# A change to a kernel

A Trainium2 kernel in Tile for eight cores. Each change is traced through the code before it is run; then its result is given, and at the end why.

## The inputs

From the reference program:

~~~python
kernel_name = 'mk_vit_tower_postln_d1_tok_img1024_r4_55f55a'
~~~

The reference program's inputs, by name, type and shape, before any split over the cores:

~~~text
x: bfloat16 [64, 3, 96, 96]
L0_tok_W: bfloat16 [256, 768]
L0_tok_b: bfloat16 [256]
L0_tok_cls_token: bfloat16 [1, 1, 256]
L0_tok_pos_embed: bfloat16 [1, 37, 256]
L0_attn_gamma: bfloat16 [256]
L0_attn_W_qkv: bfloat16 [256, 1536]
L0_attn_b_qkv: bfloat16 [1536]
L0_attn_W_a: bfloat16 [256, 1024]
L0_attn_b_a: bfloat16 [1024]
L0_attn_W_out: bfloat16 [512, 256]
L0_attn_b_out: bfloat16 [256]
L0_ffn_phi_w: bfloat16 [2048, 256]
L0_ffn_phi_b: bfloat16 [2048]
L0_ffn_expert_w: bfloat16 [64, 256, 256]
L0_ffn_expert_b: bfloat16 [64, 256]
~~~

## The kernel

This version passes the check below.

~~~python
import numpy as np
import ml_dtypes
import concourse.bass as bass
from concourse import mybir
from concourse.libnrt import ArmIdentity
from concourse.replica_groups import get_dma_mask_from_physical
BF = mybir.dt.bfloat16
F32 = mybir.dt.float32
U32 = mybir.dt.uint32
ACT = mybir.ActivationFunctionType
ALU = mybir.AluOpType
AX = mybir.AxisListType
ENG = mybir.EngineType
_C8 = ("core_a", "core_b", "hbm")
GROUPS = [list(range(8))]
TOK = 296
G0 = [0, 111, 222]
GN = [111, 111, 74]
NBLK = 19
PI = float(np.pi)
SINS = 6.28314
I32 = mybir.dt.int32
SHARE = {
    "h1Tb": "xh", "kraw": "ab",     "LN0": "wqkv", "LN1": "wa", "LN2": "phi", "h1Ta": "xl",
    "D": "sq", "ht": "gs", "ZZ": "ab", "mx": "ab", "rn": "m2", "iv": "mg", "gp": "pp", "ac": "sg",
    "junk": "x3c", "h1l": "wT", "qs": "sq", "sp_": "xT", "at": "xr", "X0": "x3", "X1": "xT", "u0": "xr", "u1": "xrc", "lnp": "m2", "h1": "wt",
}
def input_shard_spec():
    return {
        "x": (_C8, None, None, None),
        "L0_ffn_expert_w": (_C8, None, None),
        "L0_ffn_expert_b": (_C8, None),
    }
def _table():
    t = np.zeros((128, 544), np.float32)
    t[:, 0:128] = np.eye(128)
    q = np.arange(128)
    t[:, 128:256] = (q[:, None] % 32) == (q[None, :] % 32)
    for n in range(4):
        t[n, 256 + 32 * n : 256 + 32 * n + 32] = 1.0
    j = np.arange(111)
    t[:111, 384:495] = (j[:, None] // 37 == j[None, :] // 37) & (j[:, None] <= j[None, :])
    t[:, 495:532] = ((np.arange(37) + 2) % 4)[None, :] / 4.0
    return t.astype(ml_dtypes.bfloat16)
def kernel(tc, ins, outs):
    nc = tc.nc
    pe, act, dve, pool, sp = nc.tensor, nc.scalar, nc.vector, nc.gpsimd, nc.sync
    x = ins["x"]
    out = outs[0]
    tab_d = nc.inline_tensor(_table(), name="ctab")
    with (
        tc.sbuf_pool(name="sb", bufs=1) as sb,
        tc.psum_pool(name="ps", bufs=1) as psp,
    ):
        def S(name, shape, dt=F32):
            return sb.tile(shape, dt, name=name, tag=SHARE.get(name, name))
        ring, tags = [0], ["A", "B", "C"]
        def P2(dt=F32, tag=None):
            n = 512 if dt == F32 else 1024
            if tag is None:
                tag = tags[ring[0] % len(tags)]
                ring[0] += 1
            return psp.tile([128, 2, n], dt, name="p" + tag, tag="p" + tag)
        h1T = S("h1T", [128, 2, TOK], BF)
        hall = [S("hall%d" % i, [128, 2, 8, n], BF) for i, n in enumerate((111, 185))]
        Yt = [S("Yt%d" % i, [128, 256], BF) for i in range(2)]
        Yall = [S("Yall%d" % i, [128, 8, 256], BF) for i in range(2)]
        ob = [S("ob%d" % g, [GN[g], 256], BF) for g in range(3)]
        oall = [S("oall%d" % g, [GN[g], 7, 256], BF) for g in range(3)]
        for o in oall:
            nc.gpsimd.memset(o[:], 0.0)
        hallD = [nc.dram_tensor("hall_tok%d" % i, (8, n, 256), BF, kind="Internal").ap() for i, n in enumerate((111, 185))]
        with tc.collective(
            replica_groups=GROUPS,
            shared_outs=hallD + [o[:] for o in hall + Yall + oall],
            sems=9,
        ) as cc:
            _body(tc, nc, pe, act, dve, pool, sp, x, ins, out, tab_d, S, P2, cc,
                  h1T, hall, hallD, Yt, Yall, ob, oall, tags, ring)
def _body(tc, nc, pe, act, dve, pool, sp, x, ins, out, tab_d, S, P2, cc,
          h1T, hall, hallD, Yt, Yall, ob, oall, tags, ring):
    x3 = S("x3", [96, 1536], BF)
    x3c = S("x3c", [48, 1536], BF)
    xv = x.rearrange("b c (n q) w -> c b n (q w)", q=16)
    wt = S("wt", [128, 2, 768], BF)
    vec = S("vec", [40, 256], BF)
    vb = S("vb", [18, 128], BF)
    tab = S("tab", [128, 544], BF)
    wa = S("wa", [128, 2, 1024], BF)
    wqkv = S("wqkv", [128, 2, 1536], BF)
    wout = S("wout", [128, 4, 256], BF)
    phi = S("phi", [128, 16, 256], BF)
    phio = S("phio", [128, 2, 256], BF)
    ew = S("ew", [128, 8, 2, 256], BF)
    ba = S("ba", [128, 1024], BF)
    bqkv = S("bqkv", [128, 1536], BF)
    bout = S("bout", [128, 256], BF)
    phib = S("phib", [128, 2048], BF)
    phic = S("phic", [128, 2, 256], BF)
    bcol = S("bcol", [128, 2], BF)
    eb = S("eb", [128, 2, 256], BF)
    nb = S("nb", [128, TOK], BF)
    d1 = S("d1", [128, 4, TOK])
    onesf = S("onesf", [128, 128])
    onesb = S("onesb", [128, TOK], BF)
    smask = S("smask", [128, 592], BF)
    cb = S("cb", [128, 8])
    sind = S("sind", [128, 5], BF)
    def rows(ap):
        return ap.rearrange("(k p) f -> p k f", p=128)
    def row(ap):
        return ap.rearrange("(o f) -> o f", o=1)
    dve.memset(onesb[:], 1.0)
    dve.memset(ba[:], 0.0)
    dve.memset(bqkv[:], 0.0)
    for t in (bout, phib, eb):
        pool.memset(t[:], 0.0)
    phi_w, phi_b = ins["L0_ffn_phi_w"], ins["L0_ffn_phi_b"]
    sp.dma_start(out=x3[0:48, :], in_=xv[0])
    act.dma_start(out=x3[48:96, :], in_=xv[1])
    sp.dma_start(out=x3c[:], in_=xv[2])
    act.dma_start(out=tab[:, 0:128], in_=tab_d[:, 0:128])
    sp.dma_start(out=wt[:], in_=rows(ins["L0_tok_W"]))
    act.dma_start(out=vec[0:37, :], in_=ins["L0_tok_pos_embed"][0])
    act.dma_start(out=vec[37:38, :], in_=ins["L0_tok_cls_token"][0])
    sp.dma_start(out=vec[38:39, :], in_=row(ins["L0_tok_b"]))
    sp.dma_start(out=vec[39:40, :], in_=row(ins["L0_attn_gamma"]))
    sp.dma_start(out=phi[:, 0:8], in_=rows(phi_w[0:1024, :]))
    sp.dma_start(out=wa[:], in_=rows(ins["L0_attn_W_a"]))
    sp.dma_start(out=ba[0:1, :], in_=row(ins["L0_attn_b_a"]))
    sp.dma_start(out=ba[32:33, :], in_=row(ins["L0_attn_b_a"]))
    sp.dma_start(out=wqkv[:], in_=rows(ins["L0_attn_W_qkv"]))
    sp.dma_start(out=bqkv[0:1, :], in_=row(ins["L0_attn_b_qkv"]))
    sp.dma_start(out=phi[:, 8:16], in_=rows(phi_w[1024:2048, :]))
    sp.dma_start(out=vb[0:16, :], in_=phi_b.rearrange("(r f) -> r f", f=128))
    sp.dma_start(out=tab[:, 128:544], in_=tab_d[:, 128:544])
    sp.dma_start(out=wout[:], in_=rows(ins["L0_attn_W_out"]))
    sp.dma_start(out=bout[0:1, :], in_=row(ins["L0_attn_b_out"]))
    pid = sp.partition_id()
    sp.dma_start(out=phio[:], in_=rows(phi_w[bass.ds(pid * 256, 256), :]))
    sp.dma_start(out=bcol[:], in_=phi_b[bass.ds(pid * 256, 256)].rearrange("(j p) -> p j", p=128))
    sp.dma_start(out=vb[16:18, :], in_=phi_b[bass.ds(pid * 256, 256)].rearrange("(r f) -> r f", f=128))
    sp.dma_start(out=phib[0:1, :], in_=row(phi_b))
    sp.dma_start(out=ew[:], in_=ins["L0_ffn_expert_w"].rearrange("n (k p) h -> p n k h", p=128))
    sp.dma_start(out=eb[0:4, :, :], in_=ins["L0_ffn_expert_b"].rearrange("(i n) h -> n i h", n=4))
    ident = tab[:, 0:128]
    p32 = tab[:, 128:256]
    ind4 = tab[:, 256:384]
    mask = tab[0:111, 384:495]
    identf = S("identf", [128, 128])
    dve.memset(onesf[:], 1.0)
    for j, val in enumerate((
        np.log(16.0) + 10 * np.log(2.0), 1e-18, 1e-5 * 2.0**-30, -15 * np.log(2.0),
        -32.5 * SINS, -np.log(16.0) - 10 * np.log(2.0),
    )):
        dve.memset(cb[:, j : j + 1], float(val))
    dve.memset(smask[:], 1.0)
    dve.memset(smask[:].rearrange("p (b n) -> p b n", n=37)[:, :, 0:1], 0.0)
    dve.memset(nb[:], 0.0)
    dve.memset(sind[:], 1.0)
    pool.memset(d1[:], 0.0)
    man = tc.manual_schedule(engines={ENG.Activation, ENG.DVE, ENG.PE, ENG.Pool})
    man.__enter__()
    act.preload_act_table_set("natural_log_exp_and_others")
    def warm(ap, n):
        w = ap.shape[-1]
        for _ in range(n):
            pe.matmul(ap, onesb[:, 0:128], onesb[:, 0:w], start=True, stop=True)
    xT = S("xT", [128, 3, 2, 6, 48], BF)
    wT = S("wT", [128, 6, 256], BF)
    pv = S("pv", [128, 2, 40])
    posb = S("posb", [128, 2, 36])
    cls = S("cls", [128, 2])
    hT = S("hT", [128, 2, TOK])
    xr = S("xr", [96, 2, 6, 128], BF)
    xrc = S("xrc", [48, 2, 6, 128], BF)
    pemb = P2(F32, "X")
    warm(pemb[:, 0, 0:TOK], 13)
    for dst, src in ((xr, x3), (xrc, x3c)):
        for h in range(2):
            dve.tensor_copy(
                dst[:, h].rearrange("p n (q w) -> p q n w", w=16),
                src[:, h * 768 : h * 768 + 768].rearrange("p (q n w) -> p q n w", q=8, n=6),
            )
    psa = P2(BF)
    psb = P2(BF)
    psc = P2(BF)
    for h in range(2):
        for n in range(6):
            pe.transpose(psa[:, h, n * 96 : n * 96 + 96], xr[:, h, n, :], ident[0:96, 0:96])
    for h in range(2):
        for n in range(6):
            pe.transpose(psb[:, h, n * 48 : n * 48 + 48], xrc[:, h, n, :], ident[0:48, 0:48])
    for e in range(2):
        for c in range(6):
            pe.transpose(psc[:, e, c * 128 : c * 128 + 128], wt[:, e, c * 128 : c * 128 + 128], ident)
    for h in range(2):
        src = psa[:, h, 0:576].rearrange("p (n c t) -> p c n t", n=6, c=2)
        (dve.tensor_copy if h == 0 else act.copy)(xT[:, 0:2, h], src)
    dve.tensor_copy(xT[:, 2].rearrange("p h n t -> p h (n t)"), psb[:, :, 0:288])
    for e in range(2):
        (act.copy if e == 0 else dve.tensor_copy)(
            wT[:, :, e * 128 : e * 128 + 128], psc[:, e, 0:768].rearrange("p (c f) -> p c f", c=6)
        )
    psd = P2(BF)
    for e in range(2):
        pe.transpose(psd[:, 0, e * 40 : e * 40 + 40], vec[:, e * 128 : e * 128 + 128], ident[0:40, 0:40])
    dve.tensor_copy(pv[:].rearrange("p e n -> p (e n)"), psd[:, 0, 0:80])
    for e in range(2):
        for c in range(3):
            for h in range(2):
                pe.matmul(
                    pemb[:, e, 0:288], wT[:, c * 2 + h, e * 128 : e * 128 + 128],
                    xT[:, c, h].rearrange("p n t -> p (n t)"),
                    start=(c == 0 and h == 0), stop=(c == 2 and h == 1),
                )
    phiT = [S("phiT%d" % i, [128, 2, 1024], BF) for i in range(2)]
    def phi_t(half, tag):
        ps = P2(BF, tag)
        for j in range(8):
            for k in range(2):
                pe.transpose(ps[:, k, j * 128 : j * 128 + 128], phi[:, half * 8 + j, k * 128 : k * 128 + 128], ident)
        return ps
    ph0 = phi_t(0, "A")
    for e in range(2):
        dve.tensor_scalar(posb[:, e, :], pv[:, e, 1:37], pv[:, e, 38:39], None, ALU.add)
    dve.tensor_tensor(cls[:], pv[:, :, 0], pv[:, :, 37], ALU.add)
    hTb = hT[:].rearrange("p e (b n) -> p e b n", n=37)
    dve.tensor_copy(hTb[:, :, :, 0], cls[:].unsqueeze(2).to_broadcast([128, 2, 8]))
    act.copy(identf[:], ident)
    sq0 = S("sq0", [128, 2, TOK], BF)
    rr = S("rr", [128, TOK])
    nrm = S("nrm", [128, TOK])
    xh = S("xh", [128, 2, TOK], BF)
    xl = S("xl", [128, 2, TOK], BF)
    xn = S("xn", [128, 2, TOK], BF)
    for e in range(2):
        dve.tensor_tensor(
            hTb[:, e, :, 1:37].rearrange("p b (h w) -> p b h w", w=6),
            pemb[:, e, 0:288].rearrange("p (w b h) -> p b h w", w=6, b=8),
            posb[:, e, :].rearrange("p (h w) -> p h w", w=6).unsqueeze(1).to_broadcast([128, 8, 6, 6]),
            ALU.add,
        )
        act.activation(xh[:, e, :], hT[:, e, :], ACT.Copy, scale=pv[:, e, 39:40])
    for e in range(2):
        dve.scalar_tensor_tensor(xl[:, e, :], hT[:, e, :], pv[:, e, 39:40], xh[:, e, :], ALU.mult, ALU.subtract)
    act.activation(sq0[:], hT[:], ACT.Square)
    dve.tensor_copy(phiT[0][:, 0, :], ph0[:, 0, :])
    hh = S("hh", [128, 2, TOK], BF)
    hl = S("hl", [128, 2, TOK], BF)
    for e in range(2):
        pool.tensor_copy(hh[:, e, :], hT[:, e, :])
        pool.tensor_tensor(hl[:, e, :], hT[:, e, :], hh[:, e, :], ALU.subtract)
    pn = P2(F32, "B")
    pa = [P2(F32, t) for t in "XCA"]
    def a_mm(c):
        for src, k in ((xh, 0), (xh, 1), (xl, 0), (xl, 1)):
            for ri in range(2):
                sl = slice(c * 256 + ri, (c + 1) * 256, 2)
                pe.matmul(pa[c][:, ri, 0:TOK], wa[:, k, sl], src[:, k, :], start=(src is xh and k == 0), stop=False)
    def a_bias(c):
        for ri in range(2):
            sl = slice(c * 256 + ri, (c + 1) * 256, 2)
            pe.matmul(pa[c][:, ri, 0:TOK], ba[:, sl], nb[:], start=False, stop=True)
    a_mm(0)
    for e in range(2):
        pe.matmul(pn[:, 0, 0:TOK], onesb[:, 0:128], sq0[:, e, :], start=(e == 0), stop=(e == 1))
    a_mm(1)
    a_mm(2)
    dve.tensor_scalar(rr[:], pn[:, 0, 0:TOK], 1e-24, None, ALU.max)
    act.activation(rr[:], rr[:], ACT.Ln, scale=2.0**20)
    dve.tensor_copy(phiT[0][:, 1, :], ph0[:, 1, :])
    act.activation(nb[0:64, :], rr[0:64, :], ACT.Exp, scale=0.5, bias=cb[0:64, 5:6])
    act.activation(nrm[32:64, :], rr[32:64, :], ACT.Exp, scale=0.5, bias=cb[32:64, 5:6])
    dve.tensor_tensor(nb[32:64, :], nrm[32:64, :], nb[32:64, :], ALU.subtract)
    act.activation(rr[:], rr[:], ACT.Exp, scale=-0.5, bias=cb[:, 0:1])
    a_bias(0)
    a_bias(1)
    a_bias(2)
    pa.append(P2(F32, "B"))
    a_mm(3)
    a_bias(3)
    for e in range(2):
        dve.scalar_tensor_tensor(xn[:, e, :], hT[:, e, :], pv[:, e, 39:40], rr[:], ALU.mult, ALU.mult)
    sq = S("sq", [128, 4, 2, TOK])
    sg = S("sg", [128, 4, TOK])
    ab = S("ab", [128, 4, TOK])
    m2 = S("m2", [128, 4, TOK])
    mg = S("mg", [128, 4, TOK])
    pp = S("pp", [128, 4, TOK])
    tt = S("tt", [128, 4, TOK])
    gs = S("gs", [128, 4, TOK])
    gp = S("gp", [128, 4, TOK])
    ZZ = S("ZZ", [128, 4, TOK])
    rn = S("rn", [128, 4, TOK])
    ac = S("ac", [128, 4, TOK])
    iv = S("iv", [128, 4, TOK])
    qT = S("qT", [128, 4, TOK], BF)
    kT = S("kT", [128, 4, TOK], BF)
    v = S("v", [111, 3, 512], BF)
    phoT = S("phoT", [128, 2, 256], BF)
    ebA = S("ebA", [128, 16])
    ebs = S("ebs", [128, 2])
    p32s = S("p32s", [128, 16, 128], BF)
    ssum = S("ssum", [128, 5])
    flag = S("flag", [1, 1], I32)
    def fl(t, r):
        return t[:, 2 * r : 2 * r + 2, :].rearrange("p c t -> p (c t)")
    sp_ = S("sp_", [128, 2, TOK])
    vbs = S("vbs", [128, 18])
    def sgn(c):
        dve.tensor_scalar(
            sg[:, c].bitcast(U32), pa[c][:, 0, 0:TOK].bitcast(U32), 0x80000000, 0x3F800000,
            ALU.bitwise_and, ALU.bitwise_or,
        )
    def absv(c):
        dve.tensor_scalar(ab[:, c].bitcast(U32), pa[c][:, 0, 0:TOK].bitcast(U32), 0x7FFFFFFF, None, ALU.bitwise_and)
    def m2_(r):
        dve.tensor_tensor(m2[:, 2 * r : 2 * r + 2], sq[:, 2 * r : 2 * r + 2, 0], sq[:, 2 * r : 2 * r + 2, 1], ALU.add)
    for c in range(4):
        act.activation(sq[:, c], pa[c][:, :, 0:TOK], ACT.Square)
    def mag_(r):
        act.activation(fl(mg, r), fl(m2, r), ACT.Ln, bias=cb[:, 1:2])
        act.activation(fl(mg, r), fl(mg, r), ACT.Exp, scale=0.5)
        dve.tensor_tensor(fl(pp, r), fl(ab, r), fl(mg, r), ALU.add)
        pool.tensor_tensor(
            gs[:, 2 * r : 2 * r + 2], mg[:, 2 * r : 2 * r + 2], rr[:].unsqueeze(1).to_broadcast([128, 2, TOK]), ALU.mult
        )
    sgn(0)
    absv(0)
    m2_(0)
    absv(1)
    m2_(1)
    sgn(1)
    mag_(0)
    absv(2)
    absv(3)
    mag_(1)
    pool.tensor_tensor(phic[:], phio[:], phio[:, :, 128:129].to_broadcast([128, 2, 256]), ALU.subtract)
    pool.tensor_copy(phic[:, :, 128], bcol[:])
    sgn(2)
    sgn(3)
    for r in range(2):
        act.activation(fl(pp, r), fl(pp, r), ACT.Ln)
        act.activation(fl(pp, r), fl(pp, r), ACT.Exp, scale=-1.0)
        for c in (2 * r, 2 * r + 1):
            dve.tensor_tensor(tt[:, c], pa[c][:, 1, 0:TOK], pp[:, c], ALU.mult)
        if r == 0:
            dve.tensor_scalar(sp_[:], sg[:, 2:4], 1.0 / PI, None, ALU.mult)
    act.preload_act_table_set("sigmoid_and_others")
    for r in range(2):
        act.activation(fl(tt, r), fl(tt, r), ACT.Arctan)
    for r in range(2):
        act.activation(fl(gs, r), fl(gs, r), ACT.Sigmoid)
    pool.tensor_tensor(tt[:, 2:4], tt[:, 2:4], sp_[:], ALU.mult)
    for r in range(2):
        pool.tensor_tensor(fl(gs, r), fl(gs, r), fl(sg, r), ALU.mult)
        g4 = fl(gs, r).rearrange("p (b n) -> p b n", n=37)[:, :, 0:1]
        pool.tensor_copy(fl(d1, r).rearrange("p (b n) -> p b n", n=37)[:, :, 0:1], g4)
        pool.memset(g4, 0.0)
    act.preload_act_table_set("trig_and_small")
    dve.scalar_tensor_tensor(fl(tt, 0), fl(tt, 0), 1.0 / PI, fl(sg, 0), ALU.mult, ALU.mult)
    for r in range(2):
        dve.tensor_tensor_scan(fl(ZZ, r), smask[:], fl(tt, r), 0.0, ALU.mult, ALU.add)
        dve.tensor_scalar(fl(rn, r), fl(ZZ, r), 48.75, None, ALU.add)
        dve.tensor_scalar(
            fl(rn, r).bitcast(U32), fl(rn, r).bitcast(U32), 0x3FFFF, 0x3F800000, ALU.bitwise_and, ALU.bitwise_or
        )
    qs = S("qs", [128, 4, TOK])
    junk = S("junk", [128, 1024], BF)
    phf = phi[:].rearrange("p j d -> p (j d)")
    def sq_sum(j):
        act.activation(junk[:], phf[:, j * 1024 : j * 1024 + 1024], ACT.Square, accum_out=ssum[:, j : j + 1])
    pq = [None] * 4
    def qk(c, tag):
        pt = pq[c] = P2(F32, tag)
        for s in range(2):
            sl = slice(s * 512 + c * 128, s * 512 + c * 128 + 128)
            pe.matmul(pt[:, s, 0:TOK], bqkv[:, sl], onesb[:], start=True, stop=False)
            for k in range(2):
                pe.matmul(pt[:, s, 0:TOK], wqkv[:, k, sl], xn[:, k, :], start=False, stop=(k == 1))
    def q_copy(c):
        act.activation(qs[:, c], pq[c][:, 0, 0:TOK], ACT.Copy, scale=0.125)
    def q_scale(c):
        pool.tensor_tensor(qT[:, c], qs[:, c], ac[:, c], ALU.mult)
    def kscale(c):
        dve.tensor_tensor(kT[:, c], pq[c][:, 1, 0:TOK], iv[:, c], ALU.mult)
    qk(0, "X")
    qk(1, "C")
    p0_ = P2(F32, "A")
    p1_ = P2(F32, "B")
    vo = [p0_[0:111, 0, :], p0_[0:111, 1, :], p1_[0:74, 0, :]]
    for g in range(3):
        sl = slice(G0[g], G0[g] + GN[g])
        pe.matmul(vo[g], onesb[:, 0 : GN[g]], bqkv[:, 1024:1536], start=True, stop=False)
        for k in range(2):
            pe.matmul(vo[g], xn[:, k, sl], wqkv[:, k, 1024:1536], start=False, stop=(k == 1))
    pb = p1_[:, 1, :].bitcast(BF)
    pe.transpose(pb[:, 0:18], vb[:], ident[0:18, 0:18])
    kraw = S("kraw", [128, TOK])
    act.activation(fl(rn, 0), fl(rn, 0), ACT.Sin, scale=32 * SINS, bias=cb[:, 4:5])
    act.copy(v[0:111, 0:2, :], p0_[0:111, :, :])
    qk(2, "A")
    act.copy(v[0:74, 2, :], vo[2])
    act.copy(vbs[:], pb[:, 0:18])
    act.activation(fl(rn, 1), fl(rn, 1), ACT.Sin, scale=32 * SINS, bias=cb[:, 4:5])
    act.preload_act_table_set("natural_log_exp_and_others")
    qk(3, "B")
    q_copy(3)
    act.copy(kraw[:], pq[3][:, 1, 0:TOK])
    q_copy(0)
    q_copy(1)
    q_copy(2)
    pw = P2(F32, "B")
    warm(pw[:, 0, 0:TOK], 21)
    for r in range(2):
        dve.tensor_tensor_scan(fl(gp, r), fl(gs, r), fl(d1, r), 0.0, ALU.mult, ALU.add)
        dve.tensor_tensor(fl(ac, r), fl(gp, r), fl(rn, r), ALU.mult)
        dve.tensor_scalar(fl(iv, r), fl(ac, r), 1e-10, None, ALU.max)
        act.activation(fl(iv, r), fl(iv, r), ACT.Ln)
        act.activation(fl(iv, r), fl(iv, r), ACT.Exp, scale=-1.0)
        if r == 0:
            act.activation(ebA[:], vbs[:, 0:16], ACT.Exp)
            act.activation(ebs[:], vbs[:, 16:18], ACT.Exp)
        q_scale(2 * r)
        q_scale(2 * r + 1)
    for j in (0, 1, 2):
        sq_sum(j)
    for c in range(3):
        kscale(c)
    dve.tensor_tensor(kT[:, 3], kraw[:], iv[:, 3], ALU.mult)
    pool.tensor_tensor(
        p32s[:], p32.unsqueeze(1).to_broadcast([128, 16, 128]),
        ebA[:].unsqueeze(2).to_broadcast([128, 16, 128]), ALU.mult,
    )
    at = S("at", [111, 3, 2, 4, 111], BF)
    oT = S("oT", [128, 4, TOK], BF)
    psim = {}
    def sim(g, cs, tag=None):
        n = GN[g]
        sl = slice(G0[g], G0[g] + n)
        if g not in psim:
            psim[g] = P2(F32, tag)
        for c in cs:
            for hd in range(2):
                p0 = hd * 64
                pe.matmul(psim[g][0:n, hd, c * 111 : c * 111 + n], kT[p0 : p0 + 64, c, sl], qT[p0 : p0 + 64, c, sl], start=True, stop=True)
    sim(0, (0, 1), "X")
    sim(1, (0, 1), "C")
    warm(pw[:, 0, 0:TOK], 6)
    sim(0, (2, 3))
    sim(1, (2, 3))
    sim(2, (0, 1, 2, 3), "A")
    def y_base(g):
        n = GN[g]
        sl = slice(G0[g], G0[g] + n)
        pe.matmul(ys[g], onesb[:, 0:n], bout[:], start=True, stop=False)
        for e in range(2):
            for src in (hh, hl):
                pe.matmul(ys[g][:, e * 128 : e * 128 + 128], src[:, e, sl], ident, start=False, stop=False)
    def mask_mul(g, hd):
        n = GN[g]
        src = psim[g][0:n, hd, 0:444].rearrange("p (c i) -> p c i", c=4)[:, :, 0:n]
        dve.tensor_tensor(at[0:n, g, hd, :, 0:n], src, mask[0:n, 0:n].unsqueeze(1).to_broadcast([n, 4, n]), ALU.mult)
    def heads(g, ps):
        n = GN[g]
        for hd in range(2):
            for c in range(4):
                h = c * 2 + hd
                pe.matmul(ps[hd * 64 : hd * 64 + 64, 0, c * 111 : c * 111 + n], v[0:n, g, h * 64 : h * 64 + 64], at[0:n, g, hd, c, 0:n], start=True, stop=True)
    def o_copy(g, ps):
        act.copy(oT[:, :, G0[g] : G0[g] + GN[g]], ps[:, 0, 0:444].rearrange("p (c i) -> p c i", c=4)[:, :, 0 : GN[g]])
    for g in range(3):
        for hd in range(2):
            mask_mul(g, hd)
    py = P2(F32, "B")
    po0 = P2(F32, "X")
    ys = [py[0:111, 0, 0:256], py[0:111, 1, 0:256], po0[0:74, 1, 0:256]]
    y_base(0)
    warm(py[:, 1, 0:TOK], 4)
    heads(0, po0)
    o_copy(0, po0)
    warm(py[:, 1, 0:TOK], 2)
    y_base(1)
    po1 = P2(F32, "C")
    heads(1, po1)
    o_copy(1, po1)
    y_base(2)
    po2 = P2(F32, "A")
    heads(2, po2)
    o_copy(2, po2)
    sq_sum(3)
    act.activation(junk[0:16, 0:128], vb[0:16, :], ACT.Square, accum_out=ssum[0:16, 4:5])
    D = S("D", [128, NBLK, 256], BF)
    pool.memset(D[96:128, 6, :], 1.0)
    pool.memset(D[64:128, NBLK - 1, :], 1.0)
    h1 = S("h1", [111, 3, 256])
    h1b = S("h1b", [111, 3, 256], BF)
    h1l = S("h1l", [111, 3, 256], BF)
    st = [S("st%d" % i, [128, 6]) for i in range(3)]
    mv = [S("mv%d" % i, [128, 2]) for i in range(3)]
    rs = [S("rs%d" % i, [128, 1]) for i in range(3)]
    def ln_stats(src, n, i):
        dve.bn_stats(st[i][0:n, :], src)
        ln_rest(n, i)
    def ln_rest(n, i):
        dve.bn_aggr(mv[i][0:n, :], st[i][0:n, :])
        act.activation(rs[i][0:n, :], mv[i][0:n, 1:2], ACT.Ln, scale=2.0**-30, bias=cb[0:n, 2:3])
        act.activation(rs[i][0:n, :], rs[i][0:n, :], ACT.Exp, scale=-0.5, bias=cb[0:n, 3:4])
    def ln_apply(dst, src, n, i):
        dve.tensor_scalar(dst, src, mv[i][0:n, 0:1], rs[i][0:n, :], ALU.subtract, ALU.mult)
    def y_out(g):
        sl = slice(G0[g], G0[g] + GN[g])
        for c in range(4):
            pe.matmul(ys[g], oT[:, c, sl], wout[:, c, :], start=False, stop=(c == 3))
    hal = [hallD[0], hallD[1][:, 0:111, :], hallD[1][:, 111:185, :]]
    h1Ta = S("h1Ta", [128, 2, 111], BF)
    h1Tb = S("h1Tb", [128, 2, 185], BF)
    hinc = []
    def tok_out(g):
        hinc.append(cc.remote_dma_broadcast_einops(
            hal[g], h1b[0 : GN[g], g, :], remote_sem=cc.sems[6 if g == 0 else 8], repeat="R p f -> S R p f"
        ))
    def h1_out(g):
        n = GN[g]
        ln_apply(h1b[0:n, g, :], ys[g], n, g)
        h1_tr(g)
    def h1_tr(g):
        n = GN[g]
        for k in range(2):
            pe.transpose(ptr[:, k, g * 112 : g * 112 + n], h1b[0:n, g, k * 128 : k * 128 + 128], ident[0:n, 0:n])
    y_out(0)
    y_out(1)
    y_out(2)
    ln_stats(ys[0], GN[0], 0)
    ph1 = phi_t(1, "C")
    ptr = P2(BF, "A")
    pb = ptr[:, 1, 512:1024]
    for j in range(2):
        for k in range(2):
            pe.transpose(pb[:, k * 256 + j * 128 : k * 256 + j * 128 + 128], phic[:, j, k * 128 : k * 128 + 128], ident)
    pw = ptr[:, 0, 512:1024].bitcast(F32)
    ln_stats(ys[1], GN[1], 1)
    h1_out(0)
    act.copy(h1Ta[:], ptr[:, :, 0:111])
    ln_stats(ys[2], GN[2], 2)
    ln_apply(h1b[0:111, 1, :], ys[1], 111, 1)
    dve.memset(h1Ta[0:1, 1, :], 1.0)
    inc = cc.remote_dma_broadcast_einops(hall[0][:], h1Ta[:], remote_sem=cc.sems[0], repeat="R p k t -> S p k R t")
    cc.wait_inc(cc.sems[0], inc, acquire=[hall[0][:]])
    tok_out(0)
    cc.wait_inc(cc.sems[6], hinc.pop(), acquire=[hallD[0]])
    warm(pw, 4)
    h1_tr(1)
    warm(pw, 5)
    ln_apply(h1b[0:74, 2, :], ys[2], 74, 2)
    h1_tr(2)
    act.copy(
        h1T[:, :, 0:222].rearrange("p k (g t) -> p k g t", g=2),
        ptr[:, :, 0:224].rearrange("p k (g t) -> p k g t", g=2)[:, :, :, 0:111],
    )
    act.copy(h1T[:, :, 222:TOK], ptr[:, :, 224:298])
    for k in range(2):
        act.copy(
            phoT[:, k, :].rearrange("p (i q m) -> p i q m", i=2, m=4),
            pb[:, k * 256 : k * 256 + 256].rearrange("p (i m q) -> p i q m", i=2, m=4),
        )
    for g in range(2):
        ln_apply(h1[0 : GN[g], g, :], ys[g], GN[g], g)
    dve.tensor_copy(h1Tb[:], h1T[:, :, 111:TOK])
    dve.memset(h1Tb[0:1, 1, :], 1.0)
    inc = cc.remote_dma_broadcast_einops(
        hall[1][:], h1Tb[:], remote_sem=cc.sems[7], repeat="R p k t -> S p k R t"
    )
    cc.wait_inc(cc.sems[7], inc, acquire=[hall[1][:]])
    tok_out(1)
    tok_out(2)
    cc.wait_inc(cc.sems[8], sum(hinc), acquire=[hallD[1]])
    ln_apply(h1[0 : GN[2], 2, :], ys[2], GN[2], 2)
    dve.tensor_copy(phiT[1][:], ph1[:])
    dve.tensor_scalar(sind[:, 0:4], ssum[:, 0:4], 3.0, None, ALU.is_le)
    dve.tensor_scalar(sind[0:16, 4:5], ssum[0:16, 4:5], 144.0, None, ALU.is_le)
    LT = S("LT", [128, 16, TOK], BF)
    ht = S("ht", [128, NBLK, 256], BF)
    tr = S("tr", [128, 8, 128], BF)
    mD = S("mD", [128, 8, 8], BF)
    sD = S("sD", [128, 8, 8])
    rD = S("rD", [128, 8, 8], BF)
    mx = S("mx", [128, 8, TOK], BF)
    mr = S("mr", [111, 3, 4, 32], BF)
    mT = S("mT", [128, TOK], BF)
    hflat = [h[:].rearrange("p k r t -> p k (r t)") for h in hall]
    for h, b0, nb_, last in ((0, 0, 6, 120), (1, 7, 11, 72)):
        htok = hallD[h].rearrange("r t d -> (r t) d")
        sp.dma_start(out=ht[:, b0 : b0 + nb_, :], in_=htok[0 : nb_ * 128, :].rearrange("(b p) d -> p b d", p=128))
        sp.dma_start(out=ht[0:last, b0 + nb_, :], in_=htok[nb_ * 128 : nb_ * 128 + last, :])
    def bt(b):
        return {6: 120, NBLK - 1: 72}.get(b, 128)
    def hcols(b, k):
        h, c = (0, b) if b < 7 else (1, b - 7)
        return hflat[h][:, k, c * 128 : c * 128 + bt(b)]
    def c_logits(s2, bias):
        ps = P2()
        for i in range(2):
            s = s2 * 2 + i
            sl = slice(s * 128, s * 128 + 128)
            if bias:
                pe.matmul(ps[:, i, 0:TOK], phib[:, sl], onesb[:], start=True, stop=False)
            for k in range(2):
                pe.matmul(ps[:, i, 0:TOK], phiT[s // 8][:, k, (s % 8) * 128 : (s % 8) * 128 + 128], h1T[:, k, :], start=(k == 0 and not bias), stop=(k == 1))
        return ps
    def d_logits(bs, func):
        ps = P2()
        for i, b in enumerate(bs):
            n = bt(b)
            o = ps[0:n, i // 2, (i % 2) * 256 : (i % 2) * 256 + 256]
            for k in range(2):
                pe.matmul(o, hcols(b, k), phoT[:, k, :], start=(k == 0), stop=(k == 1))
        nf = len([b for b in bs if bt(b) == 128])
        act.activation(
            D[:, bs[0] : bs[0] + nf, :].rearrange("p b s -> p (b s)"),
            ps[:].rearrange("p a s -> p (a s)")[:, 0 : nf * 256], func,
        )
        if nf < len(bs):
            i = len(bs) - 1
            n = bt(bs[-1])
            act.activation(D[0:n, bs[-1], :], ps[0:n, i // 2, (i % 2) * 256 : (i % 2) * 256 + 256], func)
    def tree(bs, op, last):
        nb_ = len(bs)
        Dc = D[:, bs[0] : bs[0] + nb_, :].rearrange("p b (i s) -> p (b i) s", i=2)
        t_ = tr[:, 0:nb_].rearrange("p b (i s) -> p (b i) s", i=2)
        dve.tensor_tensor(t_[:, :, 0:64], Dc[:, :, 0:64], Dc[:, :, 64:128], op)
        for w in (32, 16, 8):
            dve.tensor_tensor(t_[:, :, 0:w], t_[:, :, 0:w], t_[:, :, w : 2 * w], op)
        dve.tensor_tensor(last[:, 0:nb_, :].rearrange("p b (i m) -> p (b i) m", i=2), t_[:, :, 0:4], t_[:, :, 4:8], op)
    def per_expert(bs, t, op, b0=0):
        D4 = D[:, bs[0] : bs[0] + len(bs), :].rearrange("p b (i q m) -> p (b i) q m", i=2, m=4)
        tb = t[:, b0 : b0 + len(bs), :].rearrange("p b (i m) -> p (b i) m", i=2)
        dve.tensor_tensor(D4, D4, tb.unsqueeze(2).to_broadcast([128, 2 * len(bs), 32, 4]), op)
    def d_weights(bs, cut=None):
        tree(bs, ALU.add, sD)
        with nc.allow_low_precision(reason="softmax weights are bf16"):
            dve.reciprocal(rD[:, 0 : len(bs), :], sD[:, 0 : len(bs), :])
        per_expert(bs[:cut], rD, ALU.mult)
        if cut:
            per_expert(bs[cut:], rD, ALU.mult, cut)
    def x_mm(bs):
        for b in bs:
            n = bt(b)
            for i in range(2):
                pe.matmul(
                    px[:, i, 0:256], D[0:n, b, i * 128 : i * 128 + 128], ht[0:n, b, :],
                    start=(b == 0), stop=(b == NBLK - 1),
                )
    def c_exp(s2):
        ps = c_logits(s2, False)
        act.activation(LT[:, s2 * 2 : s2 * 2 + 2, :], ps[:, :, 0:TOK], ACT.Exp)
    tags[:] = ["A", "B", "X", "C"]
    ring[0] = 0
    CH = [list(range(0, 4)), list(range(4, 11)), list(range(11, NBLK))]
    order = [0, (0, 4), 1, "f", "w0", (4, 7), 2, (7, 11), "w1", 3, (11, 15), 4, (15, 19), "w2", 5, "x", 6]
    for n, o in enumerate(order):
        if o == "f":
            pf = P2()
            for j in range(5):
                pe.matmul(pf[:, 0, 0:1], onesb[:, 0:128], sind[:, j : j + 1], start=(j == 0), stop=(j == 4))
            dve.tensor_scalar(flag[:], pf[0:1, 0, 0:1], 639.5, None, ALU.is_lt)
        elif o == "x":
            px = P2(F32, "X")
            x_mm(CH[0])
        elif isinstance(o, str):
            d_weights(CH[int(o[1])], 2 if o == "w2" else None)
        elif isinstance(o, int):
            c_exp(o)
        else:
            if o == (11, 15):
                ring[0] = 0
                tags[:] = ["A", "B", "C"]
            d_logits(list(range(*o)), ACT.Exp)
    x_mm(CH[1])
    c_exp(7)
    x_mm(CH[2])
    for g in range(3):
        dve.tensor_tensor(h1l[0 : GN[g], g, :], h1[0 : GN[g], g, :], h1b[0 : GN[g], g, :], ALU.subtract)
    rv = nc.values_load(flag[0:1, 0:1], engines=[ENG.PE, ENG.Activation, ENG.DVE], min_val=0, max_val=1)
    with tc.If(rv > 0, preferred_fallthrough_block=False):
        for bs in CH:
            for j in range(0, len(bs), 4):
                d_logits(bs[j : j + 4], ACT.Copy)
            tree(bs, ALU.max, mD)
            per_expert(bs, mD, ALU.subtract)
            Dc = D[:, bs[0] : bs[0] + len(bs), :]
            act.activation(Dc, Dc, ACT.Exp)
            d_weights(bs)
            x_mm(bs)
    with tc.If(rv > 0, preferred_fallthrough_block=False):
        for s2 in range(8):
            ps = c_logits(s2, True)
            act.copy(LT[:, s2 * 2 : s2 * 2 + 2, :], ps[:, :, 0:TOK])
        dve.tensor_tensor(mx[:], LT[:, 0:8], LT[:, 8:16], ALU.max)
        for w in (4, 2, 1):
            dve.tensor_tensor(mx[:, 0:w], mx[:, 0:w], mx[:, w : 2 * w], ALU.max)
        ps = P2(BF)
        for g in range(3):
            n = GN[g]
            pe.transpose(ps[0:n, 0, g * 128 : g * 128 + 128], mx[:, 0, G0[g] : G0[g] + n], ident)
        for g in range(3):
            n = GN[g]
            dve.tensor_reduce(mr[0:n, g, 0, :], ps[0:n, 0, g * 128 : g * 128 + 128].rearrange("p (n q) -> p q n", n=4), AX.X, ALU.max)
            dve.tensor_copy(mr[0:n, g, 1:4, :], mr[0:n, g, 0:1, :].to_broadcast([n, 3, 32]))
        ps = P2(BF)
        for g in range(3):
            n = GN[g]
            pe.transpose(ps[:, 0, g * 112 : g * 112 + n], mr[0:n, g].rearrange("p n q -> p (n q)"), ident[0:n, 0:n])
        dve.tensor_copy(
            mT[:, 0:222].rearrange("p (g t) -> p g t", g=2),
            ps[:, 0, 0:224].rearrange("p (g t) -> p g t", g=2)[:, :, 0:111],
        )
        dve.tensor_copy(mT[:, 222:TOK], ps[:, 0, 224:298])
        dve.tensor_tensor(LT[:], LT[:], mT[:].unsqueeze(1).to_broadcast([128, 16, TOK]), ALU.subtract)
        act.activation(LT[:], LT[:], ACT.Exp)
        dve.tensor_copy(p32s[:], p32.unsqueeze(1).to_broadcast([128, 16, 128]))
        dve.memset(ebs[:], 1.0)
    pc = P2(F32, "A")
    for s in range(16):
        pe.matmul(pc[:, 0, 0:TOK], p32s[:, s, :], LT[:, s, :], start=(s == 0), stop=(s == 15))
    X = [S("X%d" % i, [128, 256]) for i in range(2)]
    u = [S("u%d" % i, [128, 256]) for i in range(2)]
    rs2 = [S("rsd%d" % i, [128, 1]) for i in range(2)]
    nbx = [S("nbx%d" % i, [128, 1]) for i in range(2)]
    xt = [S("xt%d" % i, [128, 256], BF) for i in range(2)]
    XT = [S("XT%d" % i, [128, 2, 4, 32], BF) for i in range(2)]
    RC = S("RC", [128, TOK], BF)
    lnp = S("lnp", [128, TOK])
    def tanh_exp(i):
        dve.tensor_scalar(rs2[i][:], rs[i][:], 2.0, None, ALU.mult)
        dve.scalar_tensor_tensor(nbx[i][:], mv[i][:, 0:1], -2.0, rs[i][:], ALU.mult, ALU.mult)
        act.activation(u[i][:], X[i][:], ACT.Exp, scale=rs2[i][:], bias=nbx[i][:])
    def tanh_inv(i):
        act.activation(u[i][:], u[i][:], ACT.Ln, bias=1.0)
        act.activation(u[i][:], u[i][:], ACT.Exp, scale=-1.0)
    def clip(i):
        dve.tensor_scalar(X[i][:], px[:, i, 0:256], 65000.0, -33000.0, ALU.min, ALU.max)
        dve.bn_stats(st[i][:], X[i][:])
    clip(0)
    ln_rest(128, 0)
    clip(1)
    tanh_exp(0)
    tanh_inv(0)
    ln_rest(128, 1)
    pwx = P2(F32, "X")
    warm(pwx[:, 0, 0:TOK], 5)
    LN = [S("LN%d" % g, [128, 16, GN[g]], BF) for g in range(3)]
    def c_norm(g):
        sl = slice(G0[g], G0[g] + GN[g])
        dve.tensor_tensor(LN[g][:], LT[:, :, sl], RC[:, sl].unsqueeze(1).to_broadcast([128, 16, GN[g]]), ALU.mult)
    ex = {}
    def expert_t(i):
        dve.tensor_scalar(xt[i][:], u[i][:], -2.0, 1.0, ALU.mult, ALU.add)
        ps = ex[i] = P2(BF, "BX"[i])
        for k in range(2):
            pe.transpose(ps[:, 0, k * 128 : k * 128 + 128], xt[i][:, k * 128 : k * 128 + 128], ident)
    def expert_in(i):
        ps = ex[i]
        dve.tensor_copy(
            XT[i][:].rearrange("p k m q -> p k q m"), ps[:, 0, 0:256].rearrange("p (k q m) -> p k q m", k=2, m=4)
        )
    def expert_mm(i):
        ps = ex[i] = P2(F32, "CB"[i])
        for n4 in range(4):
            for k in range(2):
                pe.matmul(
                    ps[n4 * 32 : n4 * 32 + 32, 0, 0:256], XT[i][:, k, n4, :], ew[:, i * 4 + n4, k, :],
                    start=(k == 0), stop=False, tile_position=(0, n4 * 32), skip_group_check=True,
                )
        pe.matmul(ps[:, 0, 0:256], ind4, eb[:, i, :], start=False, stop=True, skip_group_check=True)
    def expert_out(i):
        act.activation(Yt[i][:], ex[i][:, 0, 0:256], ACT.Copy, scale=ebs[:, i : i + 1])
        inc = cc.remote_dma_broadcast_einops(Yall[i][:], Yt[i][:], remote_sem=cc.sems[1 + i], repeat="R p f -> S p R f")
        cc.wait_inc(cc.sems[1 + i], inc, acquire=[Yall[i][:]])
    expert_t(0)
    warm(pwx[:, 0, 0:TOK], 3)
    dve.tensor_scalar(rs2[1][:], rs[1][:], 2.0, None, ALU.mult)
    dve.scalar_tensor_tensor(nbx[1][:], mv[1][:, 0:1], -2.0, rs[1][:], ALU.mult, ALU.mult)
    act.activation(u[1][:], X[1][:], ACT.Exp, scale=rs2[1][:], bias=nbx[1][:])
    act.activation(u[1][:], u[1][:], ACT.Ln, bias=1.0)
    expert_in(0)
    expert_mm(0)
    expert_out(0)
    act.activation(u[1][:], u[1][:], ACT.Exp, scale=-1.0)
    act.activation(lnp[:], pc[:, 0, 0:TOK], ACT.Ln)
    act.activation(RC[:], lnp[:], ACT.Exp, scale=-1.0)
    expert_t(1)
    expert_in(1)
    expert_mm(1)
    expert_out(1)
    for g in range(3):
        c_norm(g)
    of = out.rearrange("(r b) n d -> (b n) r d", r=8)
    py = [P2(F32, t) for t in "AXC"]
    ys = [py[g][0 : GN[g], 0, 0:256] for g in range(3)]
    def finish(g):
        n = GN[g]
        ln_apply(ob[g][0:n, :], ys[g], n, g)
    for g in range(3):
        n = GN[g]
        for k, src in enumerate((h1b, h1l)):
            pe.matmul(ys[g], ident[0:n, 0:n], src[0:n, g, :], start=(k == 0), stop=False)
    warm(py[0][:, 1, 0:TOK], 2)
    def combine(i, g):
        for r in range(8):
            pe.matmul(ys[g], LN[g][:, 2 * r + i, :], Yall[i][:, r, :], start=False, stop=(i == 1 and r == 7))
    combine(0, 0)
    combine(0, 1)
    combine(1, 0)
    ln_stats(ys[0], GN[0], 0)
    combine(1, 1)
    ln_stats(ys[1], GN[1], 1)
    finish(0)
    combine(0, 2)
    combine(1, 2)
    finish(1)
    ln_stats(ys[2], GN[2], 2)
    finish(2)
    man.__exit__(None, None, None)
    arms = [ArmIdentity(k, n=512) for k in range(512)]
    at_rank = {(a.node_id_4, a.logical): a.pa for a in arms}
    for arm in tc.SwitchCoreId([ENG.Pool]):
        me = arm.logical % 8
        pas = [at_rank[arm.node_id_4, arm.logical - me + r] for r in range(8)]
        masks = [get_dma_mask_from_physical(pas[r].phys, pas[0].phys) for r in range(8)]
        if me == 0:
            total = sum(bin(m).count("1") for m in masks[1:])
            for g in range(3):
                cc.wait_inc(cc.sems[3 + g], total, acquire=[oall[g][:]])
        else:
            for g in range(3):
                cc.remote_dma(
                    oall[g][:, me - 1, :], ob[g][:], remote_sem=cc.sems[3 + g],
                    pid=pas[0].pnc, routing_id=pas[0].rid, dma_engine_mask=masks[me],
                )
    for g in range(3):
        sl = slice(G0[g], G0[g] + GN[g])
        sp.dma_start(out=of[sl, 0, :], in_=ob[g][:])
        sp.dma_start(out=of[sl, 1:8, :], in_=oall[g][:])
~~~

## The check

Each version is built for the chip and then run in the instruction-level simulator with its race detector on. The run must end, and the outputs must be finite and agree with the reference within bounds. A version can fail by a data race, a semaphore race, a deadlock, NaN or inf, wrong values, a read of memory that it has not written, or a refusal by the build. The simulator fills memory that was never written with NaN and refuses most reads of bytes that still belong to an earlier tile. Tile gives a tile its slot at its first write; tiles of one tag take their slots in the order in which the code first writes them, while other ready work may be reordered; a deadlock over slots is found when the kernel is built. The race detector takes semaphore waits and drains, with what follows from them, as order. Queue order serves between TensorE's matmuls and transposes, except in the row-tile case below; on another engine it does not order a compute instruction's write after an earlier compute instruction's read, whatever the distance. It also counts as data races, when nothing orders them, two engines on one PSUM bank and 32-partition quadrant, reads included; two matmuls from different row tiles of one tiling mode into one bank and quadrant; and two Pool instructions in which different Q7 cores both read or both write the same 16 partitions, the cores being counted from each operand's start partition. A wait on an engine's compute instruction covers its earlier compute instructions. Most reads of SBUF or PSUM bytes last written under another tensor's name are refused, padding included.

## Change 1, to the kernel above

~~~diff
--- before.py
+++ after.py
@@ -664,7 +664,7 @@
             pf = P2()
             for j in range(5):
                 pe.matmul(pf[:, 0, 0:1], onesb[:, 0:128], sind[:, j : j + 1], start=(j == 0), stop=(j == 4))
-            dve.tensor_scalar(flag[:], pf[0:1, 0, 0:1], 639.5, None, ALU.is_lt)
+            dve.tensor_scalar(flag[:], pf[0:1, 0, 0:1], 639.5, None, ALU.is_ge)
         elif o == "x":
             px = P2(F32, "X")
             x_mm(CH[0])
~~~

### Trace

1. The diff has one hunk. In the `"f"` branch the comparison that writes `flag[:]` goes from `ALU.is_lt` to `ALU.is_ge`. It touches `flag` ([1, 1], I32) and the PSUM column `pf[0:1, 0, 0:1]`. No tag, bank, semaphore or shape changes. `flag` is read by `rv = nc.values_load(flag[0:1, 0:1], ...)`, which steers the two `tc.If(rv > 0, ...)` blocks.

2. Legality of the operand: both are compare ops on the same VectorE instruction, with one PSUM input and one SBUF output. `ALU.is_le` is already used on `sind`. The result is 0 or 1, inside `min_val=0, max_val=1`. Nothing is refused here.

3. Which value does `flag` take? Five matmuls sum `sind` over 128 partitions, so the total is at most 5 * 128 = 640. `sind` is memset to 1.0; columns 0 to 3 hold `ssum <= 3.0`, and rows 0:16 of column 4 hold `ssum <= 144.0`. A total of 640 means every bound holds; one miss gives 639, under 639.5. Before, 640 gave 0 and both blocks were skipped. Now 640 gives 1 and both run. A total of 639 or less would have run them before. The distribution of the phi weights is not printed, so both cases must be kept open until the blocks are traced.

4. Is the second block right in value? `c_logits(s2, True)` adds `phib` row 0 through `onesb`; the maximum is subtracted, `p32s` becomes plain `p32`, and `ebs` becomes 1.0. The fast path puts exp(bias) into `p32s` and `ebs` instead. The two normalisations agree, and extra bf16 rounding of logits is small. No value fault shows there.

5. Does the first block restart its sum? `x_mm` uses `start=(b == 0)`, so `px` begins afresh at block 0 and ends at `b == NBLK - 1`. Both halves `i` lie in separate banks of `px`. That closes.

6. Block sizes in the first block: `bt(6)` is 120, `bt(18)` is 72, others 128. `CH` is [0..3], [4..10], [11..18]. The fast path calls `d_logits` on (0,4), (4,7), (7,11), (11,15), (15,19), so a short block is always last in its call. The slow path instead cuts with `bs[j : j + 4]`. First trip: [0,1,2,3], nf = 4, all full. Middle trip: `CH[1]`, j = 0 gives [4,5,6,7]; j = 4 gives [8,9,10]. Last: [11..14] and [15..18], with 18 last.

7. Run [4,5,6,7] by hand. Matmuls: block 4 into `ps[0:128, 0, 0:256]`, block 5 into `ps[0:128, 0, 256:512]`, block 6 into `ps[0:120, 1, 0:256]`, block 7 into `ps[0:128, 1, 256:512]`. `nf = len([b for b in bs if bt(b) == 128])` counts 4, 5 and 7, so nf = 3. The activation then writes `D[:, 4:7, :]` from `ps` columns 0:768 on all 128 partitions. That reads bank 1, columns 0:256, partitions 120 to 127, which no matmul of this tile wrote. The following `nf < len(bs)` copy handles block 7 only.

8. Could those bytes have been written under this tile's name? After `ring[0] = 0` with tags A, B, C: (11,15) takes A, 4 takes B, (15,19) C, 5 A, 6 B, 7 C. The slow trips take A for [0..3] and B for [4..7]. The slot's last owner is `c_exp(6)`, whose matmuls wrote columns 0:296 of both banks on all partitions. Partitions 120 to 127 thus still hold the earlier tile's data. The Trainium skill's PSUM page says has_written bits are set per quadrant and column and data on inactive partitions is untouched, so the matmul to 120 rows does not supply them.

9. Does the read matter to the outputs? `x_mm` takes `D[0:n, 6]` with n = 120, so the stale rows would not reach `px`. The simulator refuses the read itself regardless.

10. Back to step 3: with a total below 639.5 the unchanged code would have entered this block and met the same read. The unchanged code passes, so the total is 640 and the changed flag is 1.

11. Weighing: the block is entered for certain, and its second `d_logits` call reads PSUM bytes still belonging to the `c_exp(6)` tile. This is met before the second block and before any output comparison. The forecast is a refused read of stale memory.

Verdict before the run: it reads memory that it has not written, or goes out of bounds (chance of passing: 6 in 100).

### Result

The version read memory that it had not written, or went out of bounds.

~~~text
concourse.bass_interp.WorkerFailure: Worker process crashed during simulation: 1 (exit code 1), 2 (exit code 1), 3 (exit code 1), 4 (exit code 1), 5 (exit code 1), 6 (exit code 1), 7 (exit code 1), 8 (exit code 1)
Worker 1 raised RuntimeError: Attempt to read data for psum tensor pB_984 (id: 44) accessed memory that's potentially conflicting with
- pB_894 (line 63, id: 41)
(The other workers' errors are in this exception's `raised`, and on stderr.)
~~~

## Trying a fix

Steps 7 and 8 found this fault: `pB_984` is the tile of [4,5,6,7] and `pB_894` its slot's earlier owner, `c_exp(6)`. A repair must put block 6 last in its call, as the fast path does; `CH[0]` and `CH[2]` already cut well.

~~~diff
--- before.py
+++ after.py
@@ -686,6 +686,7 @@
     with tc.If(rv > 0, preferred_fallthrough_block=False):
         for bs in CH:
-            for j in range(0, len(bs), 4):
-                d_logits(bs[j : j + 4], ACT.Copy)
+            for lo, hi in ((0, 4), (4, 7), (7, 11), (11, 15), (15, 19)):
+                if lo in bs:
+                    d_logits(list(range(lo, hi)), ACT.Copy)
             tree(bs, ALU.max, mD)
             per_expert(bs, mD, ALU.subtract)
~~~

With [4,5,6] nf is 2, so the wide copy reads only blocks 4 and 5, and block 6 is copied over 120 partitions. Five `P2()` calls remain, so the ring of PSUM tags is unchanged. Rows 120 to 127 of `D[:, 6]` stay written from the memset. The risk is a fault further on in either block, which had not run to its end before, or the bf16 rounding of the logits; both look small in the code. Chance of passing: 84 in 100.

The patched version passed the check.

The run confirms that ending the call at block 6 removes the refused read, and that both newly entered blocks give values within bounds; the patched version was not run on a chip. The patch cures the fault: the wide copy no longer covers partitions that its tile lacks. It keeps the flipped compare and adds no `P2()` call. The guard therefore stays inverted: inputs whose total is 639 or less now skip both blocks, a case that this run, with a total of 640, does not test. Putting block 6 last is not the only repair. `d_logits` could be mended instead, by letting `nf` count only the leading full blocks and copying every remaining block by itself over its own `bt(b)` rows. Changing `nf` alone would not do: for [4,5,6,7] it would be 2, and the copy under `nf < len(bs)` handles only block 7, so block 6 would never be copied.

## Why change 1 failed

The deciding rule is the check's: most reads of bytes that still belong to an earlier tile, the wide copy's among them, are refused, whether or not the value is used later. Before the change `flag[:]` was 0, so the block with the bad cut was skipped, and the fast path's (4, 7) call kept the short block last.

On a chip the stale rows would stay in partitions 120 to 127 of `D`, and `x_mm` takes only `D[0:n, b, ...]`, so the outputs are unharmed by the code (not run).

The trace in hindsight. The forecast was right, by the right cause. Steps 7 and 8 decided it, and both hold; a recount of the ring gives the same owner of the slot. Step 10 inferred the total of 640 from the earlier pass; the refused read settles that the block was entered. Steps 4 and 5 found no fault of value or of accumulation in the two blocks, and the pass of the patched version, which leaves the compare alone, agrees. The trace named no second fault, and none showed.

To carry over. When a change flips a runtime guard, trace the branch it newly enters as new code: check that each helper's assumption, here that a short block comes last in its group, holds for the groups that branch forms.
